# A change to a kernel

A Trainium2 kernel in raw Bass. Each change is traced through the code before it is run; then its result is given, and at the end why.

## The inputs

From the reference program:

~~~python
kernel_name = 'mk_gps_d2_gnn_r8_07d691'
~~~

The reference program's inputs, by name, type and shape:

~~~text
x: float32 [2000, 256]
src: int32 [64000]
dst: int32 [64000]
edge_attr_128: float32 [64000, 128]
edge_attr_16: float32 [64000, 16]
edge_attr_4: float32 [64000, 4]
edge_weight: float32 [64000]
L0_gnn_w1: float32 [256, 64]
L0_gnn_b1: float32 [64]
L0_gnn_kw1: float32 [128, 32]
L0_gnn_kb1: float32 [32]
L0_gnn_kw2: float32 [32, 4160]
L0_gnn_kb2: float32 [4160]
L0_gnn_w2: float32 [64, 256]
L0_gnn_b2: float32 [256]
L0_gnn_g_in: float32 [256]
L0_gnn_be_in: float32 [256]
L0_gnn_m_in: float32 [256]
L0_gnn_v_in: float32 [256]
L0_gnn_g_msg: float32 [64]
L0_gnn_be_msg: float32 [64]
L0_gnn_m_msg: float32 [64]
L0_gnn_v_msg: float32 [64]
L0_gnn_g_upd: float32 [64]
L0_gnn_be_upd: float32 [64]
L0_gnn_m_upd: float32 [64]
L0_gnn_v_upd: float32 [64]
L0_gnn_g_out: float32 [256]
L0_gnn_be_out: float32 [256]
L0_gnn_m_out: float32 [256]
L0_gnn_v_out: float32 [256]
L0_mix_w_qkv: float32 [256, 768]
L0_mix_b_qkv: float32 [768]
L0_mix_kln_g: float32 [32]
L0_mix_kln_b: float32 [32]
L0_mix_vln_g: float32 [32]
L0_mix_vln_b: float32 [32]
L0_mix_w1: float32 [256, 256]
L0_mix_b1: float32 [256]
L0_mix_w2: float32 [256, 256]
L0_mix_b2: float32 [256]
L0_ffn_weight: float32 [256, 256]
L0_ffn_bias: float32 [256]
L1_gnn_W_up0: float32 [64, 64]
L1_gnn_W_up1: float32 [64, 64]
L1_gnn_M1: float32 [16, 64]
L1_gnn_M2: float32 [64, 64]
L1_gnn_M3: float32 [64, 64]
L1_gnn_M4: float32 [64, 256]
L1_gnn_W_lin0: float32 [64, 64]
L1_gnn_W_lin1: float32 [64, 64]
L1_gnn_Wsc0: float32 [64, 64]
L1_gnn_Wsc1: float32 [64, 64]
L1_gnn_Wc0: float32 [64, 5]
L1_gnn_Wc1: float32 [64, 4]
L1_gnn_WB0: float32 [64, 64]
L1_gnn_WB1: float32 [64, 64]
L1_gnn_gamma0: float32 [64]
L1_gnn_beta0: float32 [64]
L1_gnn_gamma1: float32 [64]
L1_mix_Wqkv: float32 [1536, 256]
L1_mix_Wout: float32 [256, 512]
L1_mix_bout: float32 [256]
L1_ffn_attention_mask: float32 [8, 1, 1, 512]
L1_ffn_wr: float32 [256, 1]
L1_ffn_br: float32 [1]
L1_ffn_w1: float32 [256, 1024]
L1_ffn_b1: float32 [1024]
L1_ffn_w2: float32 [1024, 256]
L1_ffn_b2: float32 [256]
~~~

## The kernel

This version passes the check below. Parts that the changes do not touch are left out, as marked.

~~~python
from contextlib import ExitStack
import concourse.bass as bass
from concourse import mybir
F32 = mybir.dt.float32
I32 = mybir.dt.int32
F32R = mybir.dt.float32r
BF16 = mybir.dt.bfloat16
ALU = mybir.AluOpType
ACT = mybir.ActivationFunctionType
AX = mybir.AxisListType
P = 128
N, D, E = 2000, 256, 64000
NT = (N + P - 1) // P
NPAD = NT * P
LAST = N - (NT - 1) * P
ET = E // P
WIN = 8
NW = N + WIN
H = 64
# ... lines 20 to 23 left out
NB = QT // QB
XT_ = QT + 2
CH = H + 1 + KH
# ... lines 27 to 30 left out
MOAT = [H1AT[-1] + 2 + 3 * i for i in range(8)]
ETP = 512
# ... lines 33 to 40 stand in the diff
OCT = 8 * P
NSLOT = 3
NCH = 500
EPS = 1e-5
SMALL = 1720
NA = 2
ARENA = 32256
RING = 7744
SEL = N // 2 - 1
RSQ0 = 1597463040
class Area:
    def __init__(self, tensor, start, end):
        self.tensor, self.at, self.end = tensor, start, end
    def take(self, n):
        a = self.at
        self.at += n
        assert self.at <= self.end, (self.at, self.end)
        return self.tensor[:, a:a + n]
def build(nc, A, out):
    ctx = ExitStack()
    with ctx:
        def sb(name, cols, dt=F32, parts=P):
# ... lines 63 to 65 left out
        arena = sb("arena", ARENA)
        ring = sb("ring", RING)
        XT = sb("XT", 2 * NPAD)[:, :].rearrange("p (k n) -> p k n", k=2)
        src = sb("src", ET, I32)
# ... lines 70 to 80 left out
        ps = ctx.enter_context(nc.psum_tensor("ps", [P, 8, 512], F32))
        sm = Area(small, 0, SMALL)
        ident = sm.take(P)
# ... lines 84 to 104 left out
        boc = sm.take(2)
        bvec = sm.take(2)
        l1v = sm.take(6).rearrange("p (v c) -> p v c", v=3)
        mvo = sm.take(4).rearrange("p (k s) -> p k s", k=2)
        sto = sm.take(2 * 4 * 6).rearrange("p (k c s) -> p k c s", k=2, c=4)
        ss = sm.take(2)
        nrm = sm.take(2)
        osc = sm.take(2)
        obi = sm.take(2)
        brc = sm.take(1)
        fb1 = sm.take(8)
# ... lines 116 to 122 stand in the diff
        def cols(off, k=2):
            return arena[:, off:off + k * NPAD].rearrange("p (k n) -> p k n", k=k)
        YT = cols(0)
        ROW = rows(4096)
        YROW = rows(8192)
# ... lines 128 to 130 left out
        MT = arena[0:H, 16384:16384 + NPAD]
# ... lines 132 to 150 left out
        AFT = r0.take(2 * 160).rearrange("p (b e) -> p b e", b=2)
# ... lines 152 to 167 left out
        wkv1 = a2.take(2048).rearrange("p (k c) -> p k c", k=2)
        GM1 = a2.take(512).rearrange("p (g c) -> p g c", g=2)
# ... lines 170 to 180 left out
        K1 = [ring[:, 6720:7232], arena[:, 29824:30336]]
        VN1 = ring[:, 7232:7744]
# ... lines 183 to 189 stand in the diff
        SS = a3.take(3 * 8 * 32).rearrange("p (o s k w) -> p o s k w", o=3, s=8, k=4)
        OH = a3.take(8 * WIN).rearrange("p (s w) -> p s w", s=8)
# ... lines 192 to 194 left out
        R3 = a3b.take(OCT // 2)
# ... lines 196 to 216 stand in the diff
        fw2 = r4.take(2048).rearrange("p (m c) -> p m c", m=8)
        OUTR = XT.rearrange("p k n -> p (k n)").rearrange("p (t d) -> p t d", d=D)
        junk = XT[:, 0, 0:N]
        mtab = nc.dram_tensor("mtab", [NPAD, H], F32, kind="Internal").ap()
        utab = nc.dram_tensor("utab", [NPAD, D], F32, kind="Internal").ap()
        lod = nc.dram_tensor("lod", [ET], F32, kind="Internal").ap()
        S = {n: sem(n) for n in (
            "s_zero", "s_idx", "s_bnl", "s_const", "s_x0", "s_x1", "s_x2", "s_w0", "s_lod", "s_lo", "s_npass", "s_dve", "s_span",
            "s_bnvar", "s_bnstd", "s_bn", "s_lt", "s_msg", "s_mt", "s_mtr", "s_mrow", "s_mtab",
            "s_wc", "s_kv", "s_kvc", "s_mx", "s_vstd", "s_kvt", "s_kvm", "s_A", "s_Am",
            "s_G", "s_Gm", "s_bv", "s_bvm", "s_h1", "s_h1e", "s_mm", "s_moe", "s_mo",
            "s_e", "s_relu", "s_tr", "s_rc", "s_mask", "s_seg", "s_oc", "s_aff", "s_ae", "s_con", "s_conc",
# ... lines 229 to 237 left out
        rowT, row, lnvar, lnstd, lny, colT, col, xtd = lnr
# ... lines 239 to 241 left out
        g1l = [sem(f"g1l{k}") for k in range(NSLOT)]
        block = ctx.enter_context(nc.Block())
        NLOAD = {}
        def fills(n, of, slots):
            return len(range(n % slots, of, slots))
# ... lines 247 to 255 left out
        def _(sp):
# ... lines 257 to 272 left out
            ld(mask32, A["mask32"], "s_const")
# ... lines 274 to 280 stand in the diff
                           (w2m.rearrange("p k c -> p (k c)"), "w2m"), (W2S.rearrange("p q j -> p (q j)"), "W2S"),
# ... lines 282 to 288 left out
            sp.dma_start(LO[:, :], lod.rearrange("(a n) -> a n", a=1).broadcast_to([P, ET])).then_inc(S["s_lo"], 16)
            sp.wait_ge(S["s_mrow"], 2)
            sp.dma_start(mtab.rearrange("(t p) h -> p t h", p=P), MROW).then_inc(S["s_mtab"], 16)
            npass = vload(sp)
            sp.wait_ge(colT[0], 8)
            with sp.Fori(0, npass) as j:
# ... lines 295 to 297 left out
                for k in range(3):
                    sp.wait_ge(eal[k], (j + 1) * fills(k, QT, 3) * 16)
                    sp.sem_inc(S["s_step"], 1)
            sp.wait_ge(S["s_ue"], 4)
            for d_, n_ in ((wkv1.rearrange("p k c -> p (k c)"), "wkv1"), (wq1.rearrange("p k c -> p (k c)"), "wq1"),
                           (woT.rearrange("p k c -> p (k c)"), "woT"), (bu.rearrange("p k c -> p (k c)"), "bu"),
                           (m1, "m1"), (m2, "m2"), (m3, "m3"), (m4, "m4"), (mask64, "mask64")):
# ... lines 305 to 311 stand in the diff
            sp.dma_start(shv.rearrange("p t k -> p (t k)"), A["sh"]).then_inc(S["s_utab"], 16)
# ... lines 313 to 317 left out
            with sp.Fori(0, npass) as j:
                sp.wait_ge(S["s_mlp"], j * MLPS + 9)
                sp.sem_inc(S["s_step"], 1)
                with sp.Fori(0, RBS) as i:
                    for k in range(3):
                        sp.wait_ge(S["s_mlp"], j * MLPS + 9 * i + 3 * k + 1)
                        for h in range(2):
                            sp.dma_start(RBF[h * H:h * H + 16, k, :],
                                         A["rbf"][bass.ds((3 * i + k) * 32 + 16 * h, 16), :]).then_inc(rbl[k], 16)
# ... lines 327 to 337 left out
        def _(pool):
# ... lines 339 to 349 left out
            with pool.Fori(0, npass) as j:
                for n in range(NQ):
# ... lines 352 to 363 stand in the diff
                if v:
                    for i in range(NT // 2):
                        act.wait_ge(rowT[v], i + 1)
                        act.activation(ROW[:, 2 * i:2 * i + 2, :].rearrange("p t d -> p (t d)"),
                                       ps[:, 4 + i % 4, :], ACT.Copy).then_inc(row[v], 1)
                act.wait_ge(lnvar[v], 1)
                act.activation(std, var, ACT.Sqrt).then_inc(lnstd[v], 1)
            def cols_out(v):
                for i in range(NT // 2):
                    c, k = divmod(i, 2)
                    act.wait_ge(colT[v], i + 1)
                    act.activation(YT[:, k, 512 * c:512 * c + 512], ps[:, i % 4, :], ACT.Copy).then_inc(col[v], 1)
# ... lines 376 to 477 left out
            for i in range(NT // 2):
                act.wait_ge(S["s_up"], i + 1)
                act.activation(UPR[:, 2 * i:2 * i + 2, :].rearrange("p t d -> p (t d)"), ps[:, 4 + i % 4, :],
                               ACT.Copy).then_inc(S["s_upr"], 1)
# ... lines 482 to 485 left out
            def collect(j, n, par):
                act.wait_ge(S["s_seg1"], j * NQ + n + 3)
                act.wait_ge(S["s_turn"], j * (NQ + 1) + n + 1)
                act.activation(EV[:, par, :], ps[:, 4, 0:D], ACT.Copy).then_inc(S["s_ev"], 1)
            def squares(u):
                for h in range(8):
                    q = act.activation(SQ1[:, 64 * h:64 * h + 64], ps[:, 6, 64 * h:64 * h + 64], ACT.Square,
# ... lines 493 to 522 stand in the diff
            act.sem_inc(S["s_ev"], 2)
            act.sem_inc(S["s_v1n"], 1)
            with act.Fori(0, npass) as j:
                for at, layer_ in enumerate((0, 1, 2, 0, 1, 0)):
                    silu(j, at, layer_)
                for o in range(NO):
                    silu(j, 3 * o + 6, 2)
# ... lines 530 to 569 stand in the diff
        @block.tensor
        def _(pe):
            def to_rows(v):
# ... lines 573 to 581 stand in the diff
                                              XT[:, k, (2 * i + t) * P:(2 * i + t + 1) * P], ident)
                    tr.then_inc(rowT[v], 1)
            def to_cols(v):
                for i in range(NT // 2):
                    c, k = divmod(i, 2)
                    pe.wait_ge(lny[v], 4 * c + 4)
                    if i >= 4:
                        pe.wait_ge(col[v], i - 3)
                    for t in range(4):
                        tr = pe.transpose(ps[:, i % 4, t * P:(t + 1) * P], YROW[:, 4 * c + t, k * P:(k + 1) * P], ident)
                    tr.then_inc(colT[v], 1)
            pe.wait_ge(S["s_const"], 16 * NLOAD["s_const"])
# ... lines 594 to 809 left out
            def weights(j, n, quad, octet):
                pe.wait_ge(S["s_prod"], j * NQ + n + 3)
                if octet is not None:
                    pe.wait_ge(S["s_silu"], j * MLPS + (3 * octet + 4 if octet else 3))
                for a in range(2):
                    c = (2 * quad + a) * P
                    for h in range(2):
                        hs = slice(h * H, (h + 1) * H)
                        mm = pe.matmul(ps[:, 2 + h, a * D:(a + 1) * D], R3[hs, c:c + P], m4[hs, :], start=True, stop=True)
                mm.then_inc(S["s_tpw"], 1)
            def segment(j, n, par, slot):
                pe.wait_ge(S["s_prod"], j * NQ + n + 4)
                pe.wait_ge(S["s_ev"], j * NQ + n + 2)
                q = Q[:, par, :, :].rearrange("p t (b c) -> p t b c", c=H)
                for k in range(4):
                    for t in range(4):
                        o = ps[32 * t:32 * t + WIN, 4, 0:D].rearrange("p (b c) -> p b c", c=H)
                        x = q[:, t, 0:4, :]
                        if k:
                            o, x = o[:, 0:k + 1:k, :], q[:, t, k + 3:8:4 - k, :]
                        mm = pe.matmul(o, SS[:, slot // 2, slot % 2 * 4 + t, k, :], x, start=(k == 0), stop=(k == 3),
                                       skip_group_check=True)
                mm.then_inc(S["s_seg1"], 1)
            def turn(j, n, par):
                pe.wait_ge(S["s_ev"], j * NQ + n + 3)
                pe.wait_ge(S["s_rmw1"], j * 4 * (NQ + 2) + 4 * (n + 2) + 1)
                for h in range(NA):
# ... lines 837 to 854 stand in the diff
                        mm = pe.matmul(ps[:, 7, g * P:(g + 1) * P], VN1[0:r, g * P:(g + 1) * P],
# ... lines 856 to 874 stand in the diff
                weights(j, 0, 0, 0)
                for o in range(NO):
                    n = 2 * o
                    weights(j, n + 1, 1, None)
                    layer(j, 3 * o + 6, o + 1, 2)
# ... lines 880 to 963 stand in the diff
                    pe.wait_ge(S["s_out"], t - 3)
                for m in range(8):
                    mm = pe.matmul(ps[:, 4 + t % 4, 0:D], HT[:, m, t * P:(t + 1) * P], fw2[:, m, :],
                                   start=(m == 0), stop=(m == 7))
                mm.then_inc(S["s_yy"], 1)
        @block.vector
        def _(dve):
            links = [0]
            def link(ins):
                links[0] += 1
                ins.then_inc(S["s_dve"], 1)
                dve.wait_ge(S["s_dve"], links[0])
            def layer_norm(v):
                for t in range(NT):
                    if v:
                        dve.wait_ge(row[v], t // 2 + 1)
                    elif t in (0, 4, 8):
                        dve.wait_ge(S[f"s_x{t // 4}"], 16 * NLOAD[f"s_x{t // 4}"])
# ... lines 982 to 1145 left out
            for i in range(8):
# ... lines 1147 to 1150 left out
                ins.then_inc(S["s_ff"], 1)
            dve.wait_ge(S["s_ff"], 8)
            dve.sem_inc(xtd[2], 1)
            layer_norm(2)
            dve.wait_ge(S["s_w1"], 16 * NLOAD["s_w1"])
# ... lines 1156 to 1160 left out
            dve.memset(acc1[:, 0:1, :], 0.0).then_inc(S["s_acc1"], 1)
            dve.wait_ge(S["s_acc1"], 2)
            link(dve.tensor_copy(base[:, :], LO[:, :]))
            dve.wait_ge(S["s_utab"], UT)
# ... lines 1165 to 1171 stand in the diff
                dve.memset(EV[:, 1, :], 0.0)
                windows(b0 + j * per + 1)
# ... lines 1174 to 1184 left out
                def add1(n, t, first):
                    if t == 0:
                        dve.wait_ge(S["s_turn"], j * (NQ + 1) + n + 3)
                    a = acc1[:, :, bass.ds(first[t], WIN)]
                    dve.wait_ge(S["s_rmw1"], j * 4 * (NQ + 2) + 4 * (n + 2) + t + 1)
                    dve.tensor_tensor(a, a, sums(t), ALU.add).then_inc(S["s_rmw1"], 1)
                def products(par, slot, part):
                    tp = ps[:, 2:4, :].rearrange("p h (a b c) -> p (h a) b c", a=2, b=4)
# ... lines 1193 to 1197 left out
                    return dve.tensor_tensor(q[:, :, 3 * part - 2:3 * part + 1, :],
                                             tp[:, :, part + 1:part + 2, :].broadcast_to([P, 4, 3, H]), x[:, :, 1:4, :],
                                             ALU.mult)
# ... lines 1201 to 1210 stand in the diff
                        dve.wait_ge(S["s_v1s"], c + 1)
                        dve.tensor_tensor(xk, xk, VS1[:, 1, :], ALU.mult).then_inc(S["s_vnf"], 1)
                        dve.wait_ge(S["s_vnf"], 12 * c + 1)
                        dve.tensor_scalar(yk.bitcast(I32), xk.bitcast(I32), 1, None,
                                          ALU.arith_shift_right).then_inc(S["s_vnf"], 1)
# ... lines 1216 to 1238 stand in the diff
                    for t in range(4):
# ... lines 1240 to 1246 left out
                        add1(n, t, first)
# ... lines 1248 to 1294 stand in the diff
            link(ins)
# ... lines 1296 to 1302 stand in the diff
            link(dve.reciprocal(osc, nrm))
# ... lines 1304 to 1330 stand in the diff
                if t:
                    link(dve.tensor_scalar(junk[:, 0:t * P], WB[:, 0:t * P], w, 0.0, ALU.is_ge, ALU.add,
                                           accum_out=cnt3[:, 0, t:t + 1]))
                link(dve.tensor_scalar(junk[:, t * P:N], WB[:, t * P:N], w, 0.0, ALU.is_gt, ALU.add,
                                       accum_out=cnt3[:, 1, t:t + 1]))
                link(dve.scalar_tensor_tensor(junk[:, 0:P], WB[:, t * P:(t + 1) * P], w, ltm, ALU.is_equal, ALU.mult,
                                              accum_out=cnt3[:, 2, t:t + 1]))
# ... lines 1338 to 1340 left out
            link(dve.tensor_tensor(mw, mw, wcol, ALU.mult))
            for t in range(NT):
                dve.wait_ge(S["s_yy"], t + 1)
                o = OUTR[:, t, :]
                link(dve.tensor_tensor(o, ps[:, 4 + t % 4, 0:D], fb2, ALU.add))
                link(dve.scalar_tensor_tensor(o, o, mw[:, t:t + 1], ROW[:, t, :], ALU.mult, ALU.add))
                dve.tensor_tensor(o, o, YROW[:, t, :], ALU.add).then_inc(S["s_out"], 1)
def kernel(**inputs):
    import numpy as np
    import concourse.bacc as _bacc
    from concourse.bass_utils import run_bass_kernel_spmd as _run
    I = {k: np.asarray(v) for k, v in inputs.items()}
    perm = np.concatenate([np.arange(64)] + [64 + 3 * np.arange(64) + x for x in range(3)])
# ... lines 1354 to 1356 left out
    def colv(v):
        return np.ascontiguousarray(v.reshape(-1, 128).T)
    def twice(v):
        return np.concatenate([v, v])
    def blocks(parts):
        a = np.zeros((128, 2, 128), np.float32)
        for n, b in enumerate(parts):
            r = 64 * (n % 2)
            a[r:r + 64, n // 2, r:r + 64] = b
        return a.reshape(128, 256)
    A = {}
# ... lines 1368 to 1386 left out
    pat = np.zeros((2, 128, 2, 128), np.float32)
# ... lines 1388 to 1424 left out
    A["b2c"] = colv(m("b2")[perm])
    A["wfT"] = kt(np.ascontiguousarray(I["L0_ffn_weight"].T[perm][:, perm]))
# ... lines 1427 to 1433 stand in the diff
        a[:w.shape[0], :64] = w
        a[64:64 + w.shape[0], :64] = w
        return a
# ... lines 1437 to 1443 stand in the diff
    A["l1v"] = np.concatenate([colv(gam), colv(bet), colv(is0)], 1)
    Wqkv = I["L1_mix_Wqkv"][:, perm]
    A["wq1"] = kt(Wqkv[0:512])
    A["wkv1"] = kt(np.ascontiguousarray(Wqkv[512:].T))
# ... lines 1448 to 1454 stand in the diff
    A["fw2"] = kt(np.ascontiguousarray(f("w2")[:, perm]))
    A["fb2"] = np.tile(f("b2")[perm], (128, 1))
# ... lines 1457 to 1469 left out
~~~

## The check

Each version is built for the chip and then run in the instruction-level simulator with its race detector on. The run must end, and the outputs must be finite and agree with the reference within bounds. A version can fail by a data race, a semaphore race, a deadlock, NaN or inf, wrong values, a read of memory that it has not written, or a refusal by the build. The simulator fills memory that was never written with NaN and refuses most reads of bytes that still belong to an earlier tile. The race detector takes semaphore waits and drains, with what follows from them, as order. Queue order serves between TensorE's matmuls and transposes, except in the row-tile case below; on another engine it does not order a compute instruction's write after an earlier compute instruction's read, whatever the distance. It also counts as data races, when nothing orders them, two engines on one PSUM bank and 32-partition quadrant, reads included; two matmuls from different row tiles of one tiling mode into one bank and quadrant; and two Pool instructions in which different Q7 cores both read or both write the same 16 partitions, the cores being counted from each operand's start partition. A wait on an engine's compute instruction covers its earlier compute instructions. Most reads of SBUF or PSUM bytes last written under another tensor's name are refused, padding included.

## Change 1, to the kernel above

~~~diff
--- before.py
+++ after.py
@@ -33,8 +33,10 @@
 ROUND = 24
 ROUNDS = -(-ET // ROUND)
 QR = ROUND // 4
-NQ = ROUNDS * QR
-NO = NQ // 2
+NQ = ET // 4
+NO = -(-NQ // 2)
+MT1 = 5
+Y1AT = [MT1 * NT + 12 + 4 * i for i in range(8)]
 MLPS = 3 * NO + 6
 RBS = ROUNDS + 1
 UT = 80
@@ -116,7 +118,6 @@
         wcol = sm.take(NT)
         cnt3 = sm.take(3 * NT).rearrange("p (c t) -> p c t", c=3)
         mw = sm.take(NT)
-        wr = sm.take(2)
         wmean = sm.take(32)
         def rows(off):
             return arena[:, off:off + NT * D].rearrange("p (t d) -> p t d", d=D)
@@ -183,7 +184,7 @@
         AM1 = ring[:, 6720:7744].rearrange("p (g c) -> p g c", g=4)
         SQ1 = wfT.rearrange("p k c -> p (k c)")
         acc1 = arena[:, 4096:4096 + NA * NPAD].rearrange("p (h n) -> p h n", h=NA)
-        a3 = Area(arena, 4096 + NA * NPAD, 23552)
+        a3 = Area(arena, 4096 + NA * NPAD, 19456)
         G1 = a3.take(NSLOT * 4 * D).rearrange("p (g s c) -> p g s c", g=NSLOT, s=4)
         Q = a3.take(2 * 4 * 8 * H).rearrange("p (g s c) -> p g s c", g=2, s=4)
         EV = a3.take(2 * D).rearrange("p (g c) -> p g c", g=2)
@@ -196,21 +197,22 @@
         RBF = a3b.take(3 * OCT // 2).rearrange("p (g e) -> p g e", g=3)
         r3 = Area(ring, 0, 2432)
         shv = r3.take(ETP * 4).rearrange("p (t k) -> p t k", k=4)
-        AR = arena[:, 18432:22528].rearrange("p (t b c) -> p t b c", b=4, c=64)
-        BR = arena[:, 26752:30848].rearrange("p (t b c) -> p t b c", b=4, c=64)
-        TMP = [arena[:, 22528 + 512 * i:23040 + 512 * i].rearrange("p (t c) -> p t c", c=64) for i in range(4)]
-        BT = cols(12320)
-        Y1 = cols(8192)
-        OT = cols(18432)
+        SQA = arena[:, 8192:8192 + 8 * NCH].rearrange("p (q b n) -> p q b n", q=2, b=4)
+        LIN = arena[:, 23552:23552 + 4 * NCH].rearrange("p (q v n) -> p q v n", q=2, v=2)
+        VV = arena[:, 25600:25600 + 2 * NCH].rearrange("p (q n) -> p q n", q=2)
+        TP = ring[:, 6720:6720 + 2 * NCH].rearrange("p (q n) -> p q n", q=2)
+        BC = arena[:, 26752:26752 + 8 * NCH].rearrange("p (b n) -> p b n", b=4)
+        Y1 = cols(19456)
+        OT = cols(12288)
         HT = cols(12320, 8)
         WB = arena[:, 28704:28704 + NPAD]
         r4 = Area(ring, 2432, 6720)
         wl = vacc[:, 0:NA * P].rearrange("p (h c) -> p h c", h=NA)
-        bdb = r4.take(256).rearrange("p (k c) -> p k c", k=2)
+        bdb = r4.take(128).rearrange("p (v c) -> p v c", v=2)
         bds = r4.take(256).rearrange("p (k c) -> p k c", k=2)
-        wc = r4.take(9 * 64).rearrange("p (v c) -> p v c", v=9)
+        wc = r4.take(9)
         pat = r4.take(512).rearrange("p (a b c) -> p a b c", a=2, b=2)
-        wrb = r4.take(256).rearrange("p (k c) -> p k c", k=2)
+        wrr = r4.take(D)
         ltm = r4.take(P)
         fb2 = r4.take(256)
         fw1 = ring[:, 0:2048].rearrange("p (k c) -> p k c", k=2)
@@ -274,7 +276,7 @@
             ld(w1g.rearrange("p k h -> p (k h)"), A["w1g"], "s_const")
             for d_, n_ in ((kw1, "kw1"), (kb1c, "kb1c"), (idd, "idd"), (w2g, "w2g"), (wV[0:CH, :], "wV"),
                            (bq, "bq"), (b1c, "b1c"), (b2c, "b2c"), (bfc, "bfc"), (boc, "boc"),
-                           (l1v.rearrange("p v c -> p (v c)"), "l1v"), (brc, "brc"), (fb1, "fb1"), (wr, "wr"),
+                           (l1v.rearrange("p v c -> p (v c)"), "l1v"), (brc, "brc"), (fb1, "fb1"),
                            (bkvr, "bkvr"), (gkv, "gkv"), (bkv, "bkv"),
                            (wkv.rearrange("p k c -> p (k c)"), "wkv"), (wqT.rearrange("p k c -> p (k c)"), "wqT"),
                            (w1m.rearrange("p k c -> p (k c)"), "w1m"), (w1p.rearrange("p k c -> p (k c)"), "w1p"),
@@ -305,7 +307,7 @@
                 ld(d_, A[n_], "s_w1")
             sp.wait_ge(S["s_o0"], 8)
             for d_, n_ in ((wl.rearrange("p k c -> p (k c)"), "wl"), (bdb.rearrange("p k c -> p (k c)"), "bdb"),
-                           (bds.rearrange("p k c -> p (k c)"), "bds"), (wc.rearrange("p k c -> p (k c)"), "wc"),
+                           (bds.rearrange("p k c -> p (k c)"), "bds"), (wc, "wc"), (wrr, "wrr"),
                            (pat.rearrange("p a b c -> p (a b c)"), "pat"), (ltm, "ltm"), (fb2, "fb2"),
                            (fw2.rearrange("p m c -> p (m c)"), "fw2")):
                 ld(d_, A[n_], "s_w4")
@@ -352,12 +354,9 @@
                     pool.wait_ge(S["s_prod"], j * NQ + n + 1)
                     pool.sem_inc(S["s_step"], 1)
                     for k in range(4):
-                        if 4 * n + k < ET:
-                            pool.indirect_dma_start(G1[:, n % NSLOT, k, :], None, utab,
-                                                    bass.IndirectOffsetOnAxis(ap=src[:, 4 * n + k:4 * n + k + 1], axis=0)
-                                                    ).then_inc(g1l[n % NSLOT], 16)
-                        else:
-                            pool.dma_start(G1[0:1, n % NSLOT, k, 0:H], mtab[0:1, :]).then_inc(g1l[n % NSLOT], 16)
+                        pool.indirect_dma_start(G1[:, n % NSLOT, k, :], None, utab,
+                                                bass.IndirectOffsetOnAxis(ap=src[:, 4 * n + k:4 * n + k + 1], axis=0)
+                                                ).then_inc(g1l[n % NSLOT], 16)
         @block.scalar
         def _(act):
             def rows_and_std(v):
@@ -493,30 +492,30 @@
                                        accum_out=VS1[:, u, h:h + 1])
                 return q
             def mix1(j, n):
-                t, f = divmod(n, 7)
+                t, f = divmod(n, MT1)
                 c = j * NT + t
-                if t < NT and f == 1:
+                if t < NT and f == 0:
                     act.wait_ge(S["s_k1"], c + 1)
                     act.wait_ge(S["s_kvt1"], j * NT + max(t - 1, 0) + 1)
                     act.activation(K1[t % 2], ps[:, 6, :], ACT.Copy)
                     squares(0).then_inc(S["s_k1q"], 1)
-                if t < NT and f == 3:
+                if t < NT and f == 1:
                     act.wait_ge(S["s_v1"], c + 1)
                     squares(1).then_inc(S["s_v1q"], 1)
-                if t < NT and f == 6:
+                if t < NT and f == 4:
                     act.wait_ge(S["s_vnf"], 12 * c + 12)
                     act.wait_ge(S["s_kvt1"], c + 1)
                     for h in range(8):
                         v = act.activation(VN1[:, 64 * h:64 * h + 64], ps[:, 6, 64 * h:64 * h + 64], ACT.Identity,
                                            scale=RK1[:, 1, h:h + 1])
                     v.then_inc(S["s_v1n"], 1)
-                if n == 7 * NT + 5:
+                if n == MT1 * NT + 6:
                     act.wait_ge(S["s_A1"], j + 1)
                     for h in range(2):
                         v = act.activation(AM1[:, 2 * h:2 * h + 2, :].rearrange("p g c -> p (g c)"), ps[:, 6 + h, :],
                                            ACT.Copy)
                     v.then_inc(S["s_Am1"], 1)
-                if n == 7 * NT + 8:
+                if n == MT1 * NT + 9:
                     act.wait_ge(S["s_G1"], j + 1)
                     act.activation(GM1.rearrange("p g c -> p (g c)"), ps[:, 6, :], ACT.Copy).then_inc(S["s_Gm1"], 1)
             act.memzero(acc1[:, 1:NA, :]).then_inc(S["s_acc1"], 1)
@@ -530,40 +529,36 @@
                     collect(j, 2 * o, 0)
                     mix1(j, 2 * o)
                     silu(j, 3 * o + 7, 1)
-                    collect(j, 2 * o + 1, 1)
+                    if 2 * o + 1 < NQ:
+                        collect(j, 2 * o + 1, 1)
                     silu(j, 3 * o + 8, 0)
                     mix1(j, 2 * o + 1)
-            for i in range(NT // 2):
-                act.wait_ge(S["s_ar"], i + 1)
-                act.activation(AR[:, 2 * i:2 * i + 2, :, :].rearrange("p t b c -> p (t b c)"), ps[:, 4 + i % 4, :],
-                               ACT.Copy).then_inc(S["s_are"], 1)
-            def back(i):
-                c, k = divmod(i, 2)
-                act.wait_ge(S["s_bt"], i + 1)
-                act.activation(BT[:, k, 512 * c:512 * c + 512], ps[:, i % 4, :], ACT.Copy).then_inc(S["s_bte"], 1)
-            for i in range(4):
-                back(i)
-            for i in range(8):
-                c, o = divmod(i, 2)
-                act.wait_ge(S["s_y1"], i + 1)
-                act.activation(Y1[:, o, 512 * c:512 * c + 512], ps[:, 4 + i % 4, :], ACT.Identity,
-                               bias=boc[:, o:o + 1]).then_inc(S["s_y1e"], 1)
-            for i in range(4, 8):
-                back(i)
-            for i in range(8):
-                c, k = divmod(i, 2)
-                act.wait_ge(S["s_o"], i + 1)
-                act.activation(OT[:, k, 512 * c:512 * c + 512], ps[:, 4 + i % 4, :], ACT.Copy).then_inc(S["s_oe"], 1)
+            for q in range(2):
+                act.wait_ge(S["s_w4"], 16 * NLOAD["s_w4"])
+                act.wait_ge(S["s_ar"], 2 * q + 1)
+                a0 = ps[:, 4 * q, 0:NCH]
+                act.activation(SQA[:, q, 0, :], a0, ACT.Square).then_inc(S["s_are"], 1)
+                act.activation(LIN[:, q, 0, :], a0, ACT.Identity, bias=wc[:, 0:1], scale=wc[:, 1:2]).then_inc(S["s_are"], 1)
+                act.activation(LIN[:, q, 1, :], a0, ACT.Identity, bias=wc[:, 5:6], scale=wc[:, 6:7]).then_inc(S["s_are"], 1)
+                for b in range(1, 4):
+                    act.wait_ge(S["s_ar"], 2 * q + 1 + b // 2)
+                    act.activation(SQA[:, q, b, :], ps[:, 4 * q + b, 0:NCH], ACT.Square).then_inc(S["s_are"], 1)
             act.wait_ge(S["s_nvar"], 1)
             act.activation(nrm, nrm, ACT.Sqrt).then_inc(S["s_nstd"], 1)
+            act.wait_ge(S["s_nr"], 2)
+            for c in range(4):
+                h, q = divmod(c, 2)
+                for k in range(2):
+                    act.activation(OT[:, k, c * NCH:(c + 1) * NCH], ps[:, 4 * q + 2 * h + k, 0:NCH], ACT.Identity,
+                                   bias=obi[:, k:k + 1], scale=osc[:, k:k + 1]).then_inc(S["s_oe"], 1)
             rows_and_std(3)
             cols_out(3)
-            for c in range(4):
-                act.wait_ge(S["s_wb"], c + 1)
-                act.activation(WB[:, 512 * c:512 * c + 512], ps[:, 4 + c, :], ACT.Identity,
-                               bias=brc[:, 0:1]).then_inc(S["s_wbe"], 1)
             for i in range(32):
                 c, m = divmod(i, 8)
+                if i == 4:
+                    for c4 in range(4):
+                        act.wait_ge(S["s_wb"], c4 + 1)
+                        act.activation(WB[:, 512 * c4:512 * c4 + 512], ps[:, 4 + c4, :], ACT.Copy).then_inc(S["s_wbe"], 1)
                 act.wait_ge(S["s_hh"], i + 1)
                 act.activation(HT[:, m, 512 * c:512 * c + 512], ps[:, i % 4, :], ACT.Gelu_apprx_tanh,
                                bias=fb1[:, m:m + 1]).then_inc(S["s_he"], 1)
@@ -573,9 +568,11 @@
                 pe.wait_ge(xtd[v], 1)
                 for i in range(NT // 2):
                     if v == 3:
-                        pe.wait_ge(xtd[v], i // 2 + 1)
+                        pe.wait_ge(xtd[v], min(-(-2 * P * (i + 1) // NCH), 4))
                     if i >= 4:
                         pe.wait_ge(row[v], i - 3)
+                    elif v == 3:
+                        pe.wait_ge(S["s_oe"], 8)
                     for t in range(2):
                         for k in range(2):
                             tr = pe.transpose(ps[:, 4 + i % 4, t * D + k * P:t * D + (k + 1) * P],
@@ -837,18 +834,18 @@
                     tr = pe.transpose(turned[:, h * P:(h + 1) * P], EV[:, par, h * P:(h + 1) * P], ident)
                 tr.then_inc(S["s_turn"], 1)
             def mix1(j, n):
-                t, f = divmod(n, 7)
+                t, f = divmod(n, MT1)
                 c = j * NT + t
-                if t < NT and f in (0, 2):
+                if t < NT and f in (0, 1):
                     if f == 0:
                         pe.wait_ge(S["s_v1n"], c + 1)
                     else:
                         pe.wait_ge(S["s_k1q"], c + 1)
                     for k in range(2):
-                        mm = pe.matmul(ps[:, 6, :], YT[:, k, t * P:(t + 1) * P], wkv1[:, k, 256 * f:256 * f + 512],
+                        mm = pe.matmul(ps[:, 6, :], YT[:, k, t * P:(t + 1) * P], wkv1[:, k, 512 * f:512 * f + 512],
                                        start=(k == 0), stop=(k == 1))
                     mm.then_inc(S["s_k1" if f == 0 else "s_v1"], 1)
-                if 1 <= t <= NT and f == 1:
+                if 1 <= t <= NT and f == 2:
                     pe.wait_ge(S["s_v1n"], c + 1)
                     r = P if t < NT else LAST
                     for g in range(4):
@@ -856,19 +853,29 @@
                                        K1[(t - 1) % 2][0:r, g * P:(g + 1) * P], start=(t == 1 and g == 0), stop=(t == NT),
                                        skip_group_check=True)
                     mm.then_inc(S["s_kvt1"], 1)
-                if n == 7 * NT + 4:
+                if n == MT1 * NT + 5:
                     pe.wait_ge(S["s_kvm1"], j + 1)
                     for g in range(4):
                         mm = pe.matmul(ps[:, 6 + g // 2, (g % 2) * D:(g % 2 + 1) * D], KVM1[:, g, :], woT[:, g, :],
                                        start=True, stop=True)
                     mm.then_inc(S["s_A1"], 1)
-                if n == 7 * NT + 7:
+                if n == MT1 * NT + 8:
                     pe.wait_ge(S["s_Am1"], j + 1)
                     for c in range(2):
                         for g in range(4):
                             mm = pe.matmul(ps[:, 6, c * D:(c + 1) * D], wq1[:, g, c * P:(c + 1) * P], AM1[:, g, :],
                                            start=(g == 0), stop=(g == 3))
                     mm.then_inc(S["s_G1"], 1)
+                if n in Y1AT:
+                    i = Y1AT.index(n)
+                    c, o = divmod(i, 2)
+                    pe.wait_ge(S["s_Gm1"], j + 1)
+                    if i >= 2:
+                        pe.wait_ge(S["s_y1e"], j * 8 + i - 1)
+                    for k in range(2):
+                        mm = pe.matmul(ps[:, 6 + i % 2, :], GM1[:, k, o * P:(o + 1) * P], YT[:, k, 512 * c:512 * c + 512],
+                                       start=(k == 0), stop=(k == 1))
+                    mm.then_inc(S["s_y1"], 1)
             with pe.Fori(0, npass) as j:
                 for at, (o, layer_) in enumerate(((0, 0), (0, 1), (0, 2), (1, 0), (1, 1), (2, 0))):
                     layer(j, at, o, layer_)
@@ -880,84 +887,70 @@
                     segment(j, n, 0, 2 * (o % 3))
                     mix1(j, n)
                     turn(j, n - 1, 1)
-                    weights(j, n + 2, 0, o + 1)
+                    if n + 1 < NQ:
+                        weights(j, n + 2, 0, o + 1)
                     layer(j, 3 * o + 7, o + 2, 1)
-                    segment(j, n + 1, 1, 2 * (o % 3) + 1)
-                    mix1(j, n + 1)
+                    if n + 1 < NQ:
+                        segment(j, n + 1, 1, 2 * (o % 3) + 1)
+                        mix1(j, n + 1)
                     layer(j, 3 * o + 8, o + 3, 0)
                     turn(j, n, 0)
-                pe.wait_ge(S["s_Gm1"], j + 1)
-                turn(j, NQ - 1, 1)
+                pe.wait_ge(S["s_y1e"], (j + 1) * 8)
                 pe.wait_ge(S["s_silu"], (j + 1) * MLPS)
                 for k in range(3):
                     pe.wait_ge(rbl[k], (j + 1) * RBS * 32)
             pe.wait_ge(S["s_base1"], 1)
             pe.wait_ge(S["s_w4"], 16 * NLOAD["s_w4"])
-            for i in range(NT // 2):
-                if i >= 4:
-                    pe.wait_ge(S["s_are"], i - 3)
-                for t in range(2):
-                    for h in range(NA):
-                        mm = pe.matmul(ps[:, 4 + i % 4, t * D + h * P:t * D + (h + 1) * P],
-                                       acc1[:, h, (2 * i + t) * P:(2 * i + t + 1) * P], wl[:, h, :], start=True, stop=True)
-                mm.then_inc(S["s_ar"], 1)
-            def back(i):
-                c, k = divmod(i, 2)
-                pe.wait_ge(S["s_b"], c // 2 + 1)
-                if i >= 4:
-                    pe.wait_ge(S["s_bte"], i - 3)
-                for t in range(4):
-                    tr = pe.transpose(ps[:, i % 4, t * P:(t + 1) * P],
-                                      BR[:, 4 * c + t, 2 * k:2 * k + 2, :].rearrange("p b c -> p (b c)"), ident)
-                tr.then_inc(S["s_bt"], 1)
-            for i in range(4):
-                back(i)
-            pe.wait_ge(S["s_Gm1"], npass)
-            for i in range(8):
-                c, o = divmod(i, 2)
-                pe.wait_ge(S["s_are"], i + 5) if i < 4 else pe.wait_ge(S["s_y1e"], i - 3)
+            def half(c):
+                return slice(c * H, (c + 1) * H)
+            def span_of(h, q):
+                return slice((2 * h + q) * NCH, (2 * h + q + 1) * NCH)
+            for q in range(2):
+                for p in range(2):
+                    for h in range(2):
+                        for r in range(2):
+                            mm = pe.matmul(ps[half(h), 4 * q + 2 * p + r, 0:NCH], wl[half(r), p, half(r)],
+                                           acc1[half(r), p, span_of(h, q)], start=True, stop=True)
+                    mm.then_inc(S["s_ar"], 1)
+            for q in range(2):
+                pe.wait_ge(S["s_b"], q + 1)
                 for k in range(2):
-                    mm = pe.matmul(ps[:, 4 + i % 4, :], GM1[:, k, o * P:(o + 1) * P], YT[:, k, 512 * c:512 * c + 512],
-                                   start=(k == 0), stop=(k == 1))
-                mm.then_inc(S["s_y1"], 1)
-            for i in range(4, 8):
-                back(i)
-            for i in range(8):
-                c, k = divmod(i, 2)
-                pe.wait_ge(S["s_bte"], i + 1)
-                pe.wait_ge(S["s_oe"], i - 3) if i >= 4 else pe.wait_ge(S["s_y1e"], i + 5)
-                pe.matmul(ps[:, 4 + i % 4, :], bdb[:, k, :], BT[:, k, 512 * c:512 * c + 512], start=True, stop=False)
-                pe.matmul(ps[:, 4 + i % 4, :], bds[:, k, :], YT[:, k, 512 * c:512 * c + 512], start=False,
-                          stop=True).then_inc(S["s_o"], 1)
+                    for h in range(2):
+                        pe.matmul(ps[:, 4 * q + 2 * h + k, 0:NCH], bds[:, k, :], YT[:, k, span_of(h, q)],
+                                  start=True, stop=False, skip_group_check=True)
+                    for r in range(2):
+                        for h in range(2):
+                            mm = pe.matmul(ps[half(r), 4 * q + 2 * h + k, 0:NCH], bdb[half(h), min(2 * k + r, 1), :],
+                                           BC[half(h), 2 * k + r, q * NCH:(q + 1) * NCH], start=False, stop=True,
+                                           skip_group_check=True)
+                    mm.then_inc(S["s_o"], 1)
             pe.wait_ge(S["s_nr"], 1)
             for o in range(2):
                 for k in range(2):
-                    mm = pe.matmul(ps[:, 0, o:o + 1], pat[:, k, o, :], ss[:, k:k + 1], start=(k == 0), stop=(k == 1))
+                    mm = pe.matmul(ps[:, 0, NCH + o:NCH + o + 1], pat[:, k, o, :], ss[:, k:k + 1], start=(k == 0),
+                                   stop=(k == 1))
             mm.then_inc(S["s_nre"], 1)
             to_rows(3)
             to_cols(3)
-            pe.wait_ge(row[3], 8)
             pe.wait_ge(S["s_fw1"], 16)
-            for c in range(4):
-                pe.wait_ge(col[3], 2 * c + 2)
-                for k in range(2):
-                    mm = pe.matmul(ps[:, 4 + c, :], wrb[:, k, :], YT[:, k, 512 * c:512 * c + 512],
-                                   start=(k == 0), stop=(k == 1))
-                mm.then_inc(S["s_wb"], 1)
-            for i in range(4):
-                pe.wait_ge(S["s_wbe"], 4)
-                for t in range(4):
-                    tr = pe.transpose(ps[:, 4 + i, t * P:(t + 1) * P], WB[:, (4 * i + t) * P:(4 * i + t + 1) * P], ident)
-                tr.then_inc(S["s_wct"], 1)
             for i in range(32):
                 c, m = divmod(i, 8)
+                pe.wait_ge(col[3], 2 * c + 2)
+                if i == 4:
+                    pe.wait_ge(row[3], 8)
+                    pe.wait_ge(S["s_wcol"], 1)
+                    for t in range(NT):
+                        tr = pe.transpose(ps[:, 4 + t // 4, t % 4 * P:(t % 4 + 1) * P],
+                                          wcol[:, t:t + 1].broadcast_to([P, P]), ident)
+                        if t % 4 == 3:
+                            tr.then_inc(S["s_wb"], 1)
                 if i >= 4:
                     pe.wait_ge(S["s_he"], i - 3)
                 for k in range(2):
                     mm = pe.matmul(ps[:, i % 4, :], fw1[:, k, m * P:(m + 1) * P], YT[:, k, 512 * c:512 * c + 512],
                                    start=(k == 0), stop=(k == 1))
                 mm.then_inc(S["s_hh"], 1)
-            pe.wait_ge(S["s_wcol"], 4)
+            pe.wait_ge(S["s_wbe"], 4)
             for t in range(NT):
                 pe.wait_ge(S["s_he"], 8 * (t // 4) + 8)
                 if t >= 4:
@@ -1165,7 +1158,7 @@
             dve.sem_inc(S["s_prod"], 3)
             dve.sem_inc(S["s_rmw1"], 1)
             with dve.Fori(0, npass) as j:
-                per = 4 + 2 * NO
+                per = 3 + 2 * NO
                 b0 = npass * (2 + 2 * NB)
                 dve.memset(turned, 0.0)
                 dve.memset(ps[:, 4, 0:D], 0.0)
@@ -1201,10 +1194,10 @@
                 for step in range(2):
                     select(0, 0, 0, step)
                 def mix1(n):
-                    t, f = divmod(n, 7)
+                    t, f = divmod(n, MT1)
                     c = j * NT + t
                     xk, tk, yk = VS1[:, 0, :], RK1[:, 0, :], RK1[:, 1, :]
-                    if t < NT and f == 4:
+                    if t < NT and f == 2:
                         dve.wait_ge(S["s_v1q"], c + 1)
                         vs = VS1.rearrange("p u h -> p (u h)")
                         dve.tensor_scalar(vs, vs, 1.0 / 64, EPS, ALU.mult, ALU.add).then_inc(S["s_v1s"], 1)
@@ -1216,23 +1209,30 @@
                         dve.wait_ge(S["s_vnf"], 12 * c + 2)
                         dve.tensor_scalar(yk.bitcast(I32), yk.bitcast(I32), -1, RSQ0, ALU.mult,
                                           ALU.add).then_inc(S["s_vnf"], 1)
-                    if t < NT and f in (4, 5):
-                        for i in ((0,), (1, 2))[f - 4]:
+                    if t < NT and f in (2, 3):
+                        for i in ((0,), (1, 2))[f - 2]:
                             dve.wait_ge(S["s_vnf"], 12 * c + 3 * i + 3)
                             dve.tensor_tensor(tk, yk, yk, ALU.mult).then_inc(S["s_vnf"], 1)
                             dve.wait_ge(S["s_vnf"], 12 * c + 3 * i + 4)
                             dve.scalar_tensor_tensor(tk, tk, -0.5, xk, ALU.mult, ALU.mult).then_inc(S["s_vnf"], 1)
                             dve.wait_ge(S["s_vnf"], 12 * c + 3 * i + 5)
                             dve.scalar_tensor_tensor(yk, tk, 1.5, yk, ALU.add, ALU.mult).then_inc(S["s_vnf"], 1)
-                    if n == 7 * NT + 3:
+                    if n == MT1 * NT + 4:
                         dve.wait_ge(S["s_kvt1"], (j + 1) * NT + 1)
                         dve.tensor_tensor(KVM1, ps[:, 7, :].rearrange("p (g c) -> p g c", g=4),
                                           mask64.unsqueeze(1).broadcast_to([P, 4, P]), ALU.mult).then_inc(S["s_kvm1"], 1)
+                    if n - 1 in Y1AT:
+                        i = Y1AT.index(n - 1)
+                        c, o = divmod(i, 2)
+                        dve.wait_ge(S["s_y1"], j * 8 + i + 1)
+                        dve.scalar_tensor_tensor(Y1[:, o, 512 * c:512 * c + 512], ps[:, 6 + i % 2, :], boc[:, o:o + 1],
+                                                 XT[:, o, 512 * c:512 * c + 512], ALU.add, ALU.add
+                                                 ).then_inc(S["s_y1e"], 1)
                 for n in range(NQ):
                     first = window_starts(4 * n - 8, 4)
                     dve.wait_ge(S["s_tpw"], j * (NQ + 1) + n + 1)
                     dve.wait_ge(S["s_seg1"], j * NQ + n + 1)
-                    dve.wait_ge(g1l[n % NSLOT], (j * (NQ // NSLOT) + n // NSLOT + 1) * 64)
+                    dve.wait_ge(g1l[n % NSLOT], (j * fills(n, NQ, NSLOT) + n // NSLOT + 1) * 64)
                     for part in range(3):
                         ins = products(n % 2, n % NSLOT, part)
                     ins.then_inc(S["s_prod"], 1)
@@ -1248,47 +1248,31 @@
                 next_windows(b0 + j * per + per)
             dve.drain().then_inc(S["s_base1"], 1)
             dve.wait_ge(S["s_w4"], 16 * NLOAD["s_w4"])
-            t0, t1, t2, t3 = TMP
-            def W(v):
-                return wc[:, v, :].unsqueeze(1).broadcast_to([P, NT // 2, 64])
-            def tt(o, a, b, op):
-                link(dve.tensor_tensor(o, a, b, op))
-            for h in range(2):
-                A_ = AR[:, h * NT // 2:(h + 1) * NT // 2, :, :]
-                B_ = BR[:, h * NT // 2:(h + 1) * NT // 2, :, :]
-                A0 = A_[:, :, 0, :]
-                dve.wait_ge(S["s_are"], 4 * h + 4)
-                tt(t0, A_[:, :, 1, :], A_[:, :, 1, :], ALU.mult)
-                tt(t1, A_[:, :, 2, :], A_[:, :, 2, :], ALU.mult)
-                tt(t0, t0, t1, ALU.add)
-                tt(t1, A_[:, :, 3, :], A_[:, :, 3, :], ALU.mult)
-                tt(t0, t0, t1, ALU.add)
-                tt(t1, A0, A0, ALU.mult)
-                tt(t2, A0, W(1), ALU.mult)
-                tt(t2, t2, W(0), ALU.add)
-                tt(t3, t1, W(3), ALU.mult)
-                tt(t2, t2, t3, ALU.add)
-                tt(t3, t0, W(4), ALU.mult)
-                tt(t2, t2, t3, ALU.add)
-                tt(t2, t2, A0, ALU.mult)
-                tt(t3, t0, W(2), ALU.mult)
-                tt(B_[:, :, 0, :], t2, t3, ALU.add)
-                tt(t2, A0, W(6), ALU.mult)
-                tt(t2, t2, W(5), ALU.add)
-                tt(t3, t1, W(7), ALU.mult)
-                tt(t2, t2, t3, ALU.add)
-                tt(t3, t0, W(8), ALU.mult)
-                tt(t2, t2, t3, ALU.add)
+            for q in range(2):
+                nodes = slice(q * NCH, (q + 1) * NCH)
+                a = [ps[:, 4 * q + b, 0:NCH] for b in range(4)]
+                q0, q1, q2, q3 = [SQA[:, q, b, :] for b in range(4)]
+                u, v, vv, tp = LIN[:, q, 0, :], LIN[:, q, 1, :], VV[:, q, :], TP[:, q, :]
+                dve.wait_ge(S["s_are"], 6 * q + 3)
+                dve.scalar_tensor_tensor(u, q0, wc[:, 3:4], u, ALU.mult, ALU.add)
+                dve.scalar_tensor_tensor(v, q0, wc[:, 7:8], v, ALU.mult, ALU.add)
+                dve.wait_ge(S["s_are"], 6 * q + 5)
+                link(dve.tensor_tensor(vv, q1, q2, ALU.add))
+                dve.wait_ge(S["s_are"], 6 * q + 6)
+                link(dve.tensor_tensor(vv, vv, q3, ALU.add))
+                link(dve.scalar_tensor_tensor(v, vv, wc[:, 8:9], v, ALU.mult, ALU.add))
+                dve.scalar_tensor_tensor(u, vv, wc[:, 4:5], u, ALU.mult, ALU.add).then_inc(S["s_bt"], 1)
                 for x in range(3):
-                    ins = dve.tensor_tensor(B_[:, :, 1 + x, :], A_[:, :, 1 + x, :], t2, ALU.mult)
-                ins.then_inc(S["s_b"], 1)
-            dve.wait_ge(S["s_y1e"], 8)
-            for k in range(2):
-                link(dve.tensor_tensor(XT[:, k, :], XT[:, k, :], Y1[:, k, :], ALU.add))
-            dve.wait_ge(S["s_oe"], 8)
-            for k in range(2):
-                for c in range(4):
-                    ins = dve.bn_stats(sto[:, k, c, :], OT[:, k, c * NCH:(c + 1) * NCH])
+                    dve.tensor_tensor(BC[:, 1 + x, nodes], a[1 + x], v, ALU.mult)
+                dve.wait_ge(S["s_bt"], 2 * q + 1)
+                dve.tensor_tensor(tp, a[0], u, ALU.mult).then_inc(S["s_bt"], 1)
+                dve.wait_ge(S["s_bt"], 2 * q + 2)
+                dve.scalar_tensor_tensor(BC[:, 0, nodes], vv, wc[:, 2:3], tp, ALU.mult, ALU.add).then_inc(S["s_b"], 1)
+            for q in range(2):
+                for k in range(2):
+                    dve.wait_ge(S["s_o"], 2 * q + k + 1)
+                    for h in range(2):
+                        ins = dve.bn_stats(sto[:, k, 2 * h + q, :], ps[:, 4 * q + 2 * h + k, 0:NCH])
             link(ins)
             for k in range(2):
                 ins = dve.bn_aggr(mvo[:, k, :], sto[:, k, :, :].rearrange("p c s -> p (c s)"))
@@ -1296,7 +1280,7 @@
             link(dve.tensor_tensor(ss, mvo[:, :, 0], mvo[:, :, 0], ALU.mult))
             dve.tensor_tensor(ss, ss, mvo[:, :, 1], ALU.add).then_inc(S["s_nr"], 1)
             dve.wait_ge(S["s_nre"], 1)
-            link(dve.tensor_copy(nrm, ps[:, 0, 0:2]))
+            link(dve.tensor_copy(nrm, ps[:, 0, NCH:NCH + 2]))
             link(dve.tensor_copy(nrm[0:H, 0:1], mvo[0:H, 0, 1:2]))
             dve.tensor_scalar(nrm, nrm, EPS, None, ALU.add).then_inc(S["s_nvar"], 1)
             dve.wait_ge(S["s_nstd"], 1)
@@ -1304,27 +1288,21 @@
             link(dve.tensor_tensor(osc, osc, l1v[:, 0, :], ALU.mult))
             link(dve.tensor_tensor(obi, mvo[:, :, 0], osc, ALU.mult))
             link(dve.tensor_tensor(obi, obi, l1v[:, 2, :], ALU.mult))
-            link(dve.tensor_tensor(obi, l1v[:, 1, :], obi, ALU.subtract))
-            dve.tensor_copy(wrb, wr.unsqueeze(2).broadcast_to([P, 2, P]))
+            dve.tensor_tensor(obi, l1v[:, 1, :], obi, ALU.subtract).then_inc(S["s_nr"], 1)
             for c in range(4):
+                dve.wait_ge(S["s_oe"], 2 * c + 2)
                 for k in range(2):
-                    xc = XT[:, k, 512 * c:512 * c + 512]
-                    ins = dve.scalar_tensor_tensor(xc, OT[:, k, 512 * c:512 * c + 512], osc[:, k:k + 1], xc, ALU.mult,
-                                                   ALU.add)
-                links[0] += 1
-                ins.then_inc(S["s_dve"], 1)
-            for c in range(4):
-                dve.wait_ge(S["s_dve"], links[0] - 3 + c)
-                for k in range(2):
-                    xc = XT[:, k, 512 * c:512 * c + 512]
-                    ins = dve.tensor_scalar(xc, xc, obi[:, k:k + 1], None, ALU.add)
+                    nodes = slice(c * NCH, (c + 1) * NCH)
+                    ins = dve.tensor_tensor(XT[:, k, nodes], Y1[:, k, nodes], OT[:, k, nodes], ALU.add)
                 ins.then_inc(xtd[3], 1)
             layer_norm(3)
-            for i in range(4):
-                dve.wait_ge(S["s_wct"], i + 1)
-                dve.tensor_copy(wcol[:, 4 * i:4 * i + 4],
-                                ps[:, 4 + i, :].rearrange("p (t c) -> p t c", c=P)[:, :, 0]).then_inc(S["s_wcol"], 1)
-            dve.wait_ge(S["s_wcol"], 4)
+            for t in range(NT):
+                dve.wait_ge(lny[3], t + 1)
+                ins = dve.scalar_tensor_tensor(OUTR[:, t, :], YROW[:, t, :], 1.0, wrr, ALU.mult,
+                                               ALU.mult, accum_out=wcol[:, t:t + 1])
+            link(ins)
+            dve.tensor_scalar(wcol, wcol, brc[:, 0:1], None, ALU.add).then_inc(S["s_wcol"], 1)
+            dve.wait_ge(S["s_wbe"], 4)
             link(dve.memset(cnt3[:, 0, 0:1], 0.0))
             for t in range(NT):
                 w = wcol[:, t:t + 1]
@@ -1427,7 +1405,7 @@
     A["bfc"] = colv(I["L0_ffn_bias"][perm])
     g1 = lambda n: I["L1_gnn_" + n]
     A["bu"] = blocks([g1("W_up0")] + [g1("W_up1")] * 3)
-    A["bdb"] = blocks([g1("WB0")] + [g1("WB1")] * 3)
+    A["bdb"] = np.tile(np.concatenate([g1("WB0"), g1("WB1")], 1), (2, 1))
     A["bds"] = blocks([g1("Wsc0")] + [g1("Wsc1")] * 3)
     def two(w):
         a = np.zeros((128, 128), np.float32)
@@ -1437,7 +1415,7 @@
     A["m1"], A["m2"], A["m3"] = two(g1("M1")), two(g1("M2")), two(g1("M3"))
     A["m4"] = np.tile(g1("M4"), (2, 1))
     A["wl"] = blocks([g1("W_lin0")] + [g1("W_lin1")] * 3)
-    A["wc"] = np.tile(np.concatenate([g1("Wc0").T.reshape(-1), g1("Wc1").T.reshape(-1)]), (128, 1))
+    A["wc"] = np.tile(np.concatenate([g1("Wc0"), g1("Wc1")], 1), (2, 1))
     gam = np.concatenate([g1("gamma0")] + [g1("gamma1")] * 3)
     bet = np.concatenate([g1("beta0"), np.zeros(192, np.float32)])
     is0 = np.concatenate([np.ones(64, np.float32), np.zeros(192, np.float32)])
@@ -1448,7 +1426,7 @@
     A["woT"] = kt(np.ascontiguousarray(I["L1_mix_Wout"][perm].T))
     A["boc"] = colv(I["L1_mix_bout"][perm])
     f = lambda n: I["L1_ffn_" + n]
-    A["wr"] = colv(f("wr")[perm, 0])
+    A["wrr"] = np.tile(f("wr")[perm, 0], (128, 1))
     A["brc"] = np.tile(f("br"), (128, 1))
     A["fw1"] = kt(f("w1")[perm])
     A["fb1"] = colv(f("b1"))
~~~

### Trace

**Step 1. The diff, hunk by hunk.**
- Constants: NQ 126 → 500//4 = 125, NO = 63, MT1 = 5, Y1AT = 92, 96, …, 120.
- `wr` goes from `small`. `a3` ends at 19456.
- Layout: SQA 8192–12192, LIN 23552–25552, VV 25600–26600, TP ring 6720–7720, BC 26752–30752, Y1 19456–23552, OT 12288–16384. r4 is repartitioned (`bdb`, `wc`, `wrr`).
- SP loads: `wr` dropped, `wc` and `wrr` loaded under `s_w4`.
- Pool: the branch for quads past ET goes.
- ACT: mix1 in five slots; the tail makes SQA, LIN, OT and WB, with WB at `i == 4`.
- PE: waits in `to_rows`; mix1 gains Y1 on banks 6 and 7; loop guards for odd NQ; a new tail on banks 0–7; WB transposes inside the `s_hh` loop.
- DVE: `per`, mix1, Y1, the `fills` wait, a new tail, `wcol` by accumulation.
- Host: `bdb`, `wc`, `wrr` arrays.

**Step 2. Counts with NQ odd.** Weights: 1 + 63 + 62 = 126 = NQ+1, which is the period in `j * (NQ + 1) + n + 1`. Turns: two per o gives 126 = NQ+1. Segments: 125, and collects 125. The last `weights(125)` needs `s_prod` ≥ 128 = 3 + 125, which products 124 supply. `turn(124)` needs `s_ev` ≥ 127 = 2 + 125. `per` = 129 = 4 + NQ keeps its old relation. Counts agree.

**Step 3. Gather slots.** Does each slot count close? Slots 0, 1 and 2 get 42, 42 and 41 fills, and the wait uses `fills(n, NQ, NSLOT)`. At a second pass, n = 0 waits `s_prod` ≥ 126, so products 122 are done, yet slot 0 was last read by n = 123. That would be an overwrite hazard with npass ≥ 2. npass comes from data that is not printed, so this stays a possible fault only. In a single pass the slots are sound.

**Step 4. mix1 in five slots.** Tile t: K at f=0, V at f=1, KV product of tile t-1 at f=2, VN1 at f=4. `512 * f` gives columns 0–511 and 512–1023, both inside wkv1's 1024. ACT copies K1 after `s_kvt1` ≥ max(t-1,0)+1, so the reader of the same K1 slot is finished. The KV product waits `s_v1n` ≥ c+1, which covers the ACT write of VN1 for tile t-1. The chain ends at n = 82 (KV), 84 (mask), 85 (A), 86 (AM1), 88 (G), 89 (GM1), in rising order.

**Step 5. Y1 in the loop.** PE i=0 at n=92 waits `s_Gm1`, so ACT has left banks 6 and 7. For i=2, `s_y1e` ≥ 1 means DVE has read bank 6. The last DVE read is at n = 121 < 125. PE ends the pass on `s_y1e` ≥ 8. Y1 starts where a3's new limit ends, so the a3 tiles cannot reach it. Whether another hidden tile lies there is left out.

**Step 6. Tail, first part.** `s_ar`: rows r use K = 64 and bank 4q+2p+r, so different row tiles never share a bank. ACT reads after `2 * q + 1 + b // 2`. DVE waits 6q+3, 6q+5 and 6q+6; the last covers ACT's reads of all four banks, and only then does DVE read them. PE overwrites banks 4q–4q+3 after `s_b` ≥ q+1, behind all those reads. In the accumulation the half h of the 64-row matmuls picks bank 4q+2h+k, so among these again two row tiles never meet in a bank. Operand dependences on DVE pass through `link`, `s_bt` or `s_b`. The polynomial is a0·(w0 + w1·a0 + w3·a0² + w4·vv) + w2·vv, as before.

**Step 7. Normalisation.** The column pair 500–501 of bank 0 is outside the 500 data columns; a `start` clears bits, not data, as the Trainium skill's PSUM page says. OT waits `s_nr` ≥ 2. `to_rows(3)` writes banks 4–7 only after `s_oe` ≥ 8. Its XT waits are 1, 2, 2, 3, 3, 4, 4, 4 over 500-column chunks, which cover each 256-column pair. DVE reads Y1 and OT before `xtd[3]`, so HT may cover them later.

**Step 8. wcol and WB.** The accumulation writes its product into OUTR, which is XT. `layer_norm(3)` waits for every `row[3]`, so PE's reads of XT are finished. A transpose of a broadcast column gives wcol[j,t] at column t·128+j, the right layout. PE waits `row[3]` ≥ 8 and `s_wcol` before it writes banks 4–7.

**Step 9. The `s_hh` loop and banks 0–3.** The removed block waited `col[3]` ≥ 2c+2 for c = 0..3, thus 8, before any `s_hh` matmul. The new loop has only `pe.wait_ge(col[3], 2 * c + 2)` inside it, so i = 0..3 wait for 2. What did `to_cols(3)` leave in banks 0–3?
- PE: `ps[:, i % 4, ...]`, so transposes i = 4, 5, 6, 7 refill banks 0, 1, 2, 3. Transpose 7 waits `col[3]` ≥ 4, so only ACT copies 0–3 are known to be finished.
- ACT: copy 4 reads `ps[:, 0, :]` after `colT[3]` ≥ 5 and raises `col[3]` to 5.
- PE then goes to `s_hh` i = 0, which writes `ps[:, 0, :]` with start. Its waits are `s_fw1` ≥ 16 and `col[3]` ≥ 2; the latter is already met.

Nothing places copy 4 before this write: 5 on `col[3]` would be needed and 4 is the most that is assured. `s_he` applies only from i = 4, and `row[3]` and `s_wcol` are also waited for only at i = 4. `s_fw1` counts a weight load whose issuing lines are left out; no printed line ties it to ACT's copies. Likewise i = 1, 2, 3 against copies 5, 6, 7.

The same bank and the same quadrants are then read by ACT and written by PE without order. The PSUM page says the hardware does not arbitrate such a pair and that readers can get wrong data.

**Step 10. Remaining places.** HT writes follow ACT's own copies, and WB is made by ACT at `i == 4` before it waits for `s_hh` 5, while PE issues the transposes before its own `s_he` wait, so no cycle forms. Final matmuls on banks 4–7 wait `s_wbe` ≥ 4. r4 needs 3593 of 4288 columns.

**Step 11. Weighing.** The gather hazard depends on a second pass. The missing order in step 9 is on every run: PE's write of bank 0 for `s_hh` 0 against ACT's column copy 4. Timing may separate them, but the detector counts waits, not time. The forecast is a data race on PSUM banks 0–3.

Verdict before the run: it fails with a data race (chance of passing: 6 in 100).

### Result

The version failed with a data race.

~~~text
PsumBankConflict: PSUM bank conflict (core 0): PE WRITE(ps) and the earlier Activation READ(ps) both use PSUM bank 0, partitions 0-31, and nothing orders them: the earlier instruction is Activation instruction #1533 and engine PE is only synchronized with Activation instructions through #1532.
Prior Instruction I-9700 : ACT Activation wait:S[colT3]>=5 out=[dt.float32@arena_set+1024:[[32256, 128], [1, 512]]] in=[dt.float32@ps_set:[[4096, 128], [1, 512]], 0, 1, 0] func=ActivationFunctionType.Copy  update:S[col3]++1
Current Instruction I-21566 :  PE Matmult wait:S[col3]>=2 out=[dt.float32@ps_set:[[4096, 128], [1, 512]]] in=[dt.float32@arena_set:[[32256, 128], [1, 512]], dt.float32@ring_set:[[7744, 128], [1, 128]]] start_tensor_calc=True stop_tensor_calc=False tile_size=(128, 128) tile_position=(0, 0) 
~~~

## Trying a fix

Step 9 found this: Activation #1533 is ACT's column copy 4, reading bank 0 after `S[colT3]>=5`, and I-21566 is the `s_hh` matmul 0 with its wait of 2. Matmuls 0 to 3 need `col[3]` at 5 to 8.

~~~diff
--- before.py
+++ after.py
@@ -936,5 +936,5 @@
             for i in range(32):
                 c, m = divmod(i, 8)
-                pe.wait_ge(col[3], 2 * c + 2)
+                pe.wait_ge(col[3], min(i + 5, 8))
                 if i == 4:
                     pe.wait_ge(row[3], 8)
~~~

Copy 4 + i is the last reader of bank i and raises `col[3]` to i + 5, so each of the first four matmuls now follows its copy. From i = 3 on the wait is 8, which also covers every YT chunk. No cycle forms: all eight transposes and copies precede both loops. What remains is a fault that the early stop hid, in the `wcol` and WB part or in values; that weighs modestly. Chance of passing: 86 in 100.

The patched version passed the check.

The run confirms that the four waits close the reported conflict; pairs 1 to 3 were never tested alone, and the patched version was not run on a chip. The patch cures the fault: each wait is just what its bank needs, and matmul 0 may still start before copies 5 to 7. Nothing of the change is lost. The gather wait of step 3 remains to mend for a second pass.

## Why change 1 failed

The deciding rule is the PSUM page's: a PE write and an ACT read on one bank and quadrant need an order. Before the change, the WB block's waits on `col[3]` for all four chunks, ahead of the `s_hh` loop, supplied it.

A chip is exposed too: the page gives `PSUM_COLLISION` and wrong data for colliding reads, and the write may also replace unread transposes (not run).

The trace in hindsight. Step 9 decided it: it named the very pair in the message.

Step 9 left `s_fw1` open, its load lines being left out; the message settles that it gives no order for copy 4. The pairs for i = 1, 2, 3 were not reported; the patched version orders them as well.

Step 3's possible gather overwrite (126 on `s_prod` covers products 122, slot 0 last read at 123) needs npass ≥ 2, and n = 1 meets it too: 127 covers products 123, slot 1 last read at 124. The patched version keeps that wait; its pass does not settle the matter, as npass is not printed. Step 5 rested on left-out lines for other tiles near Y1.

To carry over. When a block between two users of the same PSUM banks is removed or moved later, list the waits it carried, and check that the next writer still waits for the last copy out of each bank and not only for those that its own operands need.
